# Cross-attention, self-attention and top-8 expert layer on 1024 tokens

A Trainium2 kernel in raw Bass, and a series of changes to it. Each change is traced through the code, then its result is given.

The kernel takes 1024 tokens as eight tiles of 128 and pipelines three stages over them: in one call `tile(i, j, m)`, cross-attention works on tile i, self-attention on tile j and expert routing on tile m, through 21 steps r. Each engine runs its own program; the tensor engine multiplies into the eight PSUM banks, and Activation and the vector engine copy the results out. For the self-attention and routing uses listed in `SS`, `sf` counts filled banks and `sd` counts drained ones; `spos` gives each use a fixed semaphore and position, eleven positions per tile on each of the two. In the last tile `LAST_BANK` spreads most of these uses over banks 0 to 5. After the tiles, an expert loop processes the scattered rows expert by expert.

## The inputs

The reference program's inputs, by name, type and shape:

~~~text
x: float32 [32, 32, 256]
ctx_512: float32 [32, 257, 64]
L0_xattn_Wq: float32 [2048, 256]
L0_xattn_w_kc_q: float32 [16, 128, 192]
L0_xattn_w_kc_kv: float32 [16, 128, 64]
L0_xattn_W_qr: float32 [16, 192, 64]
L0_xattn_W_kr: float32 [16, 64, 64]
L0_xattn_Wo: float32 [256, 2048]
L0_attn_wq_codes: float32 [256, 2048]
L0_attn_wq_scales: float32 [8, 2048]
L0_attn_bq: float32 [2048]
L0_attn_wk_codes: float32 [256, 2048]
L0_attn_wk_scales: float32 [8, 2048]
L0_attn_bk: float32 [2048]
L0_attn_wv_codes: float32 [256, 2048]
L0_attn_wv_scales: float32 [8, 2048]
L0_attn_bv: float32 [2048]
L0_attn_wo_codes: float32 [2048, 256]
L0_attn_wo_scales: float32 [64, 256]
L0_attn_bo: float32 [256]
L0_ffn_router_weight: float32 [64, 256]
L0_ffn_gate_up_proj: float32 [64, 256, 192]
L0_ffn_down_proj: float32 [64, 96, 256]
~~~

## The kernel

This version passes the check below. Parts that the changes do not touch are left out, as marked.

~~~python
import concourse.bass as bass
from concourse import mybir
from contextlib import ExitStack
B, S, D = 32, 32, 256
NL, DC, DQ, R = 257, 64, 192, 64
H, HD = 16, 128
F = H * HD
E, I, TOPK, CAP = 64, 96, 8, 128
P = 128
T = B * S // P
BT = P // S
DCH = D // P
HP = H // 2
ROWS = BT * H * S // P
RB = ROWS // BT
QC = DQ // 2
GH = 4
GROUPS = H // GH
NOSLOT = E * CAP
ROW = D + E + 1
YROWS = (T + 1) * P
NY = 4
FC = 2
XS = ["kt1", "kt2", "cT0", "kt3", "cT1", "hT", "kt0", "qa", "qb", "cT2", "cT3", "out"]
XSPLIT = ["kt1", "kt2", "kt3", "kt0", "qa", "qb"]
XNEXT = ("hT", "kt0", "qa", "qb")
X_AT = {2: ["kt1"], 6: ["kt2"], 7: ["cT0"], 8: ["kt3"], 11: ["cT1"], 12: ["hT"], 13: ["kt0"], 14: ["qa"],
        15: ["qb", "cT2"], 19: ["cT3"], 20: ["out"]}
X_LOW_AT = {3: ["kt1"], 7: ["kt2"], 9: ["kt3"], 14: ["kt0"], 15: ["qa"], 16: ["qb"]}
SS = ["hT", "wo", "q0", "q1", "q2", "q3", "k0", "rT", "k1", "k2", "log", "k3", "sc", "v0", "pos", "v1", "v2", "v3",
      "pv0", "pv1", "pv2", "pv3"]
BEFORE = ("wo", "rT", "log", "pos")
BEHIND = {0: ["wo0"], 1: ["wo1"], 2: ["wo2"], 3: ["hT", "wo3"], 4: ["q0"], 5: ["q1"], 6: ["q2", "q3"], 7: ["k0", "rT"],
          8: ["k1", "k2", "log"], 9: ["k3"], 10: ["sc"], 11: ["v0"], 12: ["pos", "v1"], 13: ["v2"], 16: ["v3"],
          17: ["pv0", "pv1"], 18: ["pv2"], 19: ["pv3"]}
ACT_BEHIND = {3: ["hT"], 7: ["rT"], 9: ["log"], 11: ["sc", "v0"], 12: ["v1"], 13: ["v2"], 16: ["v3"],
              17: ["pv0", "pv1"], 18: ["pv2"], 19: ["pv3"]}
DVE_BEHIND = {**BEHIND, 17: ["pv0"], 18: ["pv1", "pv2"]}
FILL_AT = {3: 28, 8: 16, 12: 110}
SPREAD_AT = {13: 0, 14: 1, 15: 2, 16: 3}
WS = 16.0
STEPS = ROWS + 5
PARTS = 16
FOLD_PARTS = (0, 0, 2, 3)
PART0 = [sum(FOLD_PARTS[:g]) for g in range(GROUPS + 1)]
TILE_PARTS = dict(zip((0, 2, 3, 5, 6, 8, 9, 11, 12, 14, 15), range(PART0[GROUPS], PARTS)))
NPB = 6
BUFFER = [u % 3 for u in range(PART0[GROUPS])]
BUFFER += [(PART0[GROUPS] % 3 + n) % NPB for n in range(PARTS - PART0[GROUPS])]
NEWTON = 3
NLINKS = 6 + 2 * NEWTON
XLINKS = 2 * BT
SLINKS = NLINKS + 5
RLINKS = NLINKS + 11
NB = 8
FREE = 1
def build(nc, x, ctx_in, Wq, kcq, kckv, Wqr, Wkr, Wo_x, codes, scales, bq, bk, bv, bo, rw, gup, dnp,
          rope_cos, rope_sin, out):
    f32, bf16, f16, u32 = mybir.dt.float32, mybir.dt.bfloat16, mybir.dt.float16, mybir.dt.uint32
    ALU, ACT, AX = mybir.AluOpType, mybir.ActivationFunctionType, mybir.AxisListType
    ctx = ExitStack()
    with ctx:
        def sb(name, shape, dt=f32):
            return ctx.enter_context(nc.sbuf_tensor(name, shape, dt))
        def sem(name):
            return ctx.enter_context(nc.semaphore(name))
        bank = [ctx.enter_context(nc.psum_tensor(f"bank{n}", [P, 512], f32)) for n in range(8)]
        XE = nc.dram_tensor("expert_rows", [E * CAP, ROW], f32, kind="Internal").ap()
        Y = [nc.dram_tensor(f"expert_sums{n}", [YROWS, D], f32, kind="Internal").ap() for n in range(NY)]
# ... lines 70 to 76 left out
        X = sb("X", [P, T, D])
        M = sb("M", [P, DCH, H * DC])
        N = sb("N", [P, HP, D])
# ... lines 80 to 89 left out
        C = sb("C", [P, BT, 3, DC])
        Ct = sb("Ct", [P, BT, 3, DC])
        Cr = sb("Cr", [P, BT, 3, 2, DC])
        KTh = sb("KTh", [P, 2, NL + 1], f16)
        KTl = sb("KTl", [P, 2, NL + 1], f16)
        h1 = sb("h1", [P, D])
        h1T = sb("h1T", [P, DCH, P])
        qspace = sb("qspace", [P, BT * HP * S])
        q2 = [qspace[:, n * (BT * HP * S // 2):(n + 1) * (BT * HP * S // 2)].bitcast(f16).rearrange("p (b c s) -> p b c s", b=BT, c=HP)
              for n in range(2)]
        pr = sb("pr", [P, 2 * RB, NL])
# ... lines 101 to 113 left out
        SPACE = 4 * 2048 + 2 * 256 + 2 * 512 + 2 * 512
        space = sb("space", [P, SPACE])
        at = [0]
        def cut(n, parts=P):
            a = at[0]
            at[0] += n
            assert at[0] <= SPACE
            return space[0:parts, a:a + n]
# ... lines 122 to 137 left out
        V = cut(F)
# ... lines 139 to 214 left out
        y_link, y_ready = sem("y_link"), sem("y_ready")
        passed = sem("passed")
        def alone(e):
            e.sem_inc(passed, 1)
        block = ctx.enter_context(nc.Block())
        XBANK = (bank[4], bank[5])
        SBANK = (bank[6], bank[7])
        def xpos(name, i, more=1):
            n, i = XS.index(name), i if name in XNEXT else i + 1
            return n % 2, i * (len(XS) // 2) + n // 2 + more
        def spos(name, j, more=1):
            name = name[:2] if name[:2] == "wo" else name
            n = SS.index(name)
            if name in BEFORE:
                j = j + 1
            return n % 2, j * (len(SS) // 2) + n // 2 + more
        LAST_BANK = {**{f"{w}{n}": n for w in "qk" for n in range(4)}, **{f"pv{n}": n for n in range(4)},
                     "v0": 4, "v1": 5, "v2": 4, "v3": 5, "wo": 4}
        LAST_USER = {"k0": "q0", "k1": "q1", "k3": "q3", "v3": "v1", "log": "hT"}
        LAST_FREE = ("q0", "q1", "q2", "q3", "v0", "v1", "pv0", "pv1", "pv2", "pv3")
        def sbank(name, j):
            name = name[:2] if name[:2] == "wo" else name
            if isinstance(j, int) and j == T - 1 and name in LAST_BANK:
                return bank[LAST_BANK[name]]
            return SBANK[SS.index(name) % 2]
        def high_count(name, i):
            return (i if name in XNEXT else i + 1) * len(XSPLIT) + XSPLIT.index(name) + 1
        def wait_pos(e, sems, pos):
            e.wait_ge(sems[pos[0]], pos[1] + (FREE if sems in (xd, sd) else 0))
        def part_of(w, u):
            return w[:, u // 2, 1024 * (u % 2):1024 * (u % 2) + 1024]
        def q_halves(name, parity, half, src):
            a = 4 * (name == "qb")
            dst = q2[parity][DC * half:DC * half + DC, :, a:a + 4, :].rearrange("p b c s -> p c b s")
            return dst, src[DC * parity:DC * parity + DC, :].rearrange("p (c b s) -> p c b s", c=4, b=BT)
        @block.sync
        def _(e):
            def load_fold_first(g):
# ... lines 253 to 294 left out
            def load_context(i):
                bs = bass.ds(i * BT, BT)
                for c in range(2):
                    e.dma_start(C[:, :, c, :], ctx_in[bs, c * P:(c + 1) * P, :].rearrange("b p d -> p b d")).then_inc(ctx_ld, 16)
                e.dma_start(C[:, :, 2, :], ctx_in[bs, 2 * P, :].unsqueeze(0).to_broadcast([P, BT, DC])).then_inc(ctx_ld, 16)
# ... lines 300 to 319 left out
            def load_expert(ex, n):
                e.dma_start(gu[:, n], gup[bass.ds(ex, 1)].rearrange("o (c p) f -> p (o c) f", p=P)).then_inc(ew_in[n], 16)
                e.dma_start(dn[:, n], dnp[bass.ds(ex, 1)].rearrange("o i d -> i (o d)")).then_inc(ew_in[n], 16)
            def load_rows(ex, n):
                e.dma_start(xe[:, n], XE[bass.ds(ex * CAP, CAP), :]).then_inc(xe_in[n], 16)
# ... lines 325 to 361 left out
        def _(e):
            links = [0]
            def link(ins):
                links[0] += 1
                ins.then_inc(pool_link, 1)
                e.wait_ge(pool_link, links[0])
            link(e.memset(ident[:, :], 0.0))
            e.affine_select(out=ident[:, :], in_=ident[:, :], compare_op=ALU.not_equal, fill=1.0, base=0,
                            pattern=[[-1, P]], channel_multiplier=1).then_inc(consts, 1)
            link(e.memset(ones16[:, :], 1.0))
            e.affine_select(out=before[:, :], in_=ones16[:, :], compare_op=ALU.is_gt, fill=0.0, base=0,
                            pattern=[[1, P]], channel_multiplier=-1).then_inc(consts, 1)
            link(e.iota(iota_i[:, :], pattern=[[1, E]], base=0, channel_multiplier=0))
# ... lines 375 to 380 left out
            def rope_products(i):
                if not isinstance(i, int) or i > 0:
                    e.wait_ge(roped, i * (2 * BT))
                e.wait_ge(ctx_ld, i * 48 + 48)
# ... lines 385 to 392 left out
            def rope_sums(i, b):
                e.wait_ge(rope_link, i * 3 + 3)
                if not isinstance(i, int) or i > 0:
                    e.wait_ge(summed, i * ROWS + (RB * (b + 1) - ROWS))
                    e.wait_ge(last_ready, i * BT + (b + 1 - BT))
# ... lines 398 to 412 left out
            def scattered(j):
                e.wait_ge(scat, j * (16 * TOPK) + 16 * TOPK)
                e.sem_inc(h3_free, 1)
# ... lines 416 to 418 left out
            def part_low(u):
                e.wait_ge(w_high, u + 1)
                e.tensor_tensor(part_of(Wl, u), parts[BUFFER[u]][:, 0], part_of(Wh, u), ALU.subtract).then_inc(w_done, 1)
            for u in range(PART0[GROUPS]):
                part_low(u)
            def tile(i, m, last=False):
                if m is not None and m >= 1:
                    scatter(m - 1, (4, 5))
                if not last:
                    rope_products(i + 1)
                if m is not None and m >= 1:
                    scatter(m - 1, (6, 7))
                for b in range(BT):
                    last_rows(i, b)
                    if b == 0 and m is not None and m >= 1:
                        scattered(m - 1)
                    if i == 0:
                        for r, u in TILE_PARTS.items():
                            if RB * b <= r < RB * (b + 1):
                                part_low(u)
                    if b == BT - 1 and m is not None:
                        scatter(m, (0, 1))
                    if not last:
                        rope_sums(i + 1, b)
                if m is not None:
                    scatter(m, (2, 3))
# ... lines 445 to 469 left out
        def _(e):
# ... lines 471 to 476 left out
            def part_high(u):
                e.wait_ge(w_mul, u + 1)
                e.copy(part_of(Wh, u), parts[BUFFER[u]][:, 0]).then_inc(w_high, 1)
# ... lines 480 to 489 left out
            def x_use(name, i):
                bk_, need = xpos(name, i)
                src = XBANK[bk_]
                e.wait_ge(xf[bk_], need)
                if name == "hT":
                    dst, s = h1T[:, :, :], src[:, 0:D].rearrange("p (c t) -> p c t", c=DCH)
                elif name in ("qa", "qb"):
                    for n in range(2):
                        dst, s = q_halves(name, n, n, src)
                        ins = e.copy(dst, s)
                    ins.then_inc(x_high, 1)
                    return
                elif name[:2] == "kt":
                    e.copy(KTh[:, int(name[2]) % 2, 0:NL], src[:, 0:NL]).then_inc(x_high, 1)
                    return
                else:
                    b = int(name[2])
                    dst, s = cT[:, :, S * b:S * b + S], src[:, 0:D].rearrange("p (c t) -> p c t", c=HP)
                e.copy(dst, s).then_inc(xd[bk_], 1)
# ... lines 509 to 519 left out
            def copy_row(i, r):
                e.wait_ge(transposed, i * ROWS + r + 1)
                if r >= 2:
                    e.wait_ge(summed, i * ROWS + r - 1)
                e.copy(pT[:, r % 2], bank[2][:, 0:2 * P].rearrange("p (c t) -> p c t", c=2)).then_inc(pt_ready, 1)
            def s_use(name, j):
# ... lines 526 to 533 left out
                elif name[0] == "v":
                    e.wait_ge(sf[bk_], need)
                    e.mul(V[:, 512 * int(name[1]):512 * int(name[1]) + 512], src[:, :], 1.0 / WS).then_inc(sd[bk_], 1)
                elif name[:2] == "pv":
                    e.wait_ge(sf[bk_], need)
# ... lines 539 to 547 left out
            def spread(j, q):
                e.wait_ge(sT_ready, j + 1)
                qs = slice(32 * q, 32 * q + 32)
                e.copy(diag[qs, :, qs], sT[qs]).then_inc(diag_ready, 1)
            def tile(i, j, m, last=False):
                def uses(names):
                    for name in names:
                        t = m if name in BEFORE else j
                        if t is not None:
                            s_use(name, t)
                for r in range(STEPS):
                    if i is not None:
                        if 2 <= r <= ROWS + 1:
                            copy_row(i, r - 2)
                        if r < ROWS:
                            exp_row(i, r)
                        for name in X_AT.get(r, ()):
                            if name in XNEXT and not last:
                                x_use(name, i + 1)
                            elif name not in XNEXT and name != "out":
                                x_use(name, i)
                        if isinstance(i, int) and i == 0 and r in TILE_PARTS:
                            part_high(TILE_PARTS[r])
                    if r == 13:
                        uses(ACT_BEHIND[r])
                    if j is not None and r in SPREAD_AT and (i is not None or SPREAD_AT[r] < 2):
                        spread(j, SPREAD_AT[r])
                    if r != 13:
                        uses(ACT_BEHIND.get(r, ()))
# ... lines 577 to 587 left out
            def expert_copy(ex, n):
                e.wait_ge(e_t, ex + 1)
                e.copy(xeT[:, n % 2], bank[n % 2][:, 0:D].rearrange("p (c t) -> p c t", c=DCH)).then_inc(e_tc, 1)
            def experts(j, last):
                for n in range(NB):
                    if not (last and n == NB - 1):
# ... lines 594 to 601 left out
        def _(e):
# ... lines 603 to 608 left out
            LINKS = {"x": (x_link, XLINKS), "s": (s_link, SLINKS), "r": (r_link, RLINKS), "n": (n_link, 0)}
# ... lines 610 to 614 left out
            def root_guess(var, y, t, which, base):
                link(e.tensor_scalar(var, var, 1e-5, None, ALU.add), which, base)
                link(e.tensor_scalar(t.bitcast(u32), var.bitcast(u32), 1, None, ALU.logical_shift_right), which, base)
                link(e.tensor_scalar(y.bitcast(u32), t.bitcast(u32), -1.0, float(0x5f3759df), ALU.mult, ALU.add), which, base)
# ... lines 619 to 646 left out
            def part_mul(u):
                e.wait_ge(w_in[BUFFER[u]], 80 * BUFFER[:u + 1].count(BUFFER[u]))
                e.scalar_tensor_tensor(parts[BUFFER[u]][:, 0], parts[BUFFER[u]][:, 0], WS, parts[BUFFER[u]][:, 1], ALU.mult, ALU.mult).then_inc(w_mul, 1)
# ... lines 650 to 679 left out
            def norm_root(which, base, mv, rs):
                root_guess(mv[:, 1:2], rs[:, 0:1], rs[:, 1:2], which, base)
                root_steps(mv[:, 1:2], rs[:, 0:1], rs[:, 1:2], which, base, (0,))
            def norm_apply(dst, t, which, base, mv, rs, ready):
                src = X[:, bass.ds(t, 1), :].rearrange("p o d -> p (o d)")
                root_steps(mv[:, 1:2], rs[:, 0:1], rs[:, 1:2], which, base, range(1, NEWTON))
                e.tensor_scalar(dst[:, 0:D], src, mv[:, 0:1], rs[:, 0:1], ALU.subtract, ALU.mult).then_inc(ready, 1)
            def x_low(name, i):
# ... lines 688 to 690 left out
                if name[:2] == "kt":
                    b = int(name[2]) % 2
                    ins = e.tensor_tensor(KTl[:, b, 0:NL], src[:, 0:NL], KTh[:, b, 0:NL], ALU.subtract)
                else:
                    for n in range(2):
# ... lines 696 to 698 left out
            def max_row(i, r):
                e.wait_ge(scored, i * ROWS + r + 1)
                s = r % (2 * RB)
                e.tensor_reduce(nmax[:, s:s + 1], bank[r % 2][:, 0:NL], AX.X, ALU.max, negate=True).then_inc(maxed, 1)
            def normalise(i, b):
                e.wait_ge(summed, i * ROWS + RB * (b + 1))
# ... lines 705 to 718 left out
            def softmax_sum(j):
                e.wait_ge(s_expd, j + 1)
                link(e.tensor_reduce(ssum[:, :], sS, AX.X, ALU.add), "s", j)
                link(e.reciprocal(sinv[:, :], ssum[:, :]), "s", j)
            def softmax_end(j):
                link(e.tensor_tensor(sS, sS, sinv[:, :].unsqueeze(2).to_broadcast([P, H, S]), ALU.mult), "s", j)
                e.transpose(sT, sS).then_inc(sT_ready, 1)
            def s_use(name, j):
                bk_, need = spos(name, j)
                src = sbank(name, j)
                if name[0] in "qk":
                    e.wait_ge(sf[bk_], need)
                    g, w = int(name[1]), int(name[0] == "k")
                    e.scalar_tensor_tensor((qS, kS)[w][:, 4 * g:4 * g + 4, :], src[:, :].rearrange("p (h t) -> p h t", h=4), 1.0 / WS,
                                           bqk[:, w, 4 * g:4 * g + 4].unsqueeze(2).to_broadcast([P, 4, P]), ALU.mult, ALU.add).then_inc(sd[bk_], 1)
                elif name == "sc":
# ... lines 735 to 739 left out
                    e.nop().then_inc(shifted, 1)
                elif name == "hT":
                    e.wait_ge(s_high, j * 5 + 1)
                    e.tensor_tensor(h2l, src[:, 0:D].rearrange("p (c t) -> p c t", c=DCH), h2h, ALU.subtract).then_inc(sd[bk_], 1)
                elif name[:2] == "pv":
                    g = int(name[2])
                    e.wait_ge(s_high, j * 5 + g + 2)
                    e.tensor_tensor(oTl[:, 4 * g:4 * g + 4, :], src[:, :].rearrange("p (h t) -> p h t", h=4),
                                    oTh[:, 4 * g:4 * g + 4, :], ALU.subtract).then_inc(sd[bk_], 1)
                elif name == "log":
                    e.wait_ge(sf[bk_], need)
                    e.tensor_copy(lg[:, :], src[:, 0:E]).then_inc(sd[bk_], 1)
# ... lines 752 to 755 left out
                    link(e.max_index(topi[:, :], top[:, :], lg[:, :]), "r", j)
                elif name == "pos":
                    e.wait_ge(sf[bk_], need)
                    link(e.tensor_tensor(sv[:, :], src[:, 0:E], slot0[:, :], ALU.add), "r", j)
                    e.scalar_tensor_tensor(sv2[:, :], src[:, 0:E], float(CAP), sv[:, :], ALU.is_lt, ALU.mult).then_inc(sd[bk_], 1)
                    e.wait_ge(sd[bk_], need + FREE)
            def counted(j):
                link(e.tensor_tensor(count[:, :], count[:, :], mask[:, :], ALU.add), "r", j)
            def chosen(j):
                link(e.tensor_copy(topf[:, :], topi[:, :]), "r", j)
                link(e.tensor_tensor(oh, iota_e[:, :].unsqueeze(1).to_broadcast([P, TOPK, E]),
                                     topf[:, :].unsqueeze(2).to_broadcast([P, TOPK, E]), ALU.is_equal), "r", j)
            def mark(j):
                with nc.allow_low_precision(reason="zeros and ones"):
                    e.tensor_reduce(mask[:, :], oh.rearrange("p k e -> p e k"), AX.X, ALU.add).then_inc(mask_ready, 1)
                e.wait_ge(mask_ready, j + 1)
            def weigh(j):
                e.wait_ge(e_ready, j * 2 + 2)
                link(e.reciprocal(einv[:, :], esum[:, :]), "r", j)
                link(e.tensor_scalar(h3[:, D:D + E], h3[:, D:D + E], einv[:, :], None, ALU.mult), "r", j)
                link(e.tensor_scalar(h3[:, D + E:ROW], h3[:, D + E:ROW], float(P), None, ALU.add), "r", j)
            def place(j):
                link(e.tensor_tensor(oh2, oh, sv2[:, :].unsqueeze(1).to_broadcast([P, TOPK, E]), ALU.mult), "r", j)
                link(e.tensor_reduce(slotf[:, :], oh2, AX.X, ALU.add), "r", j)
                e.tensor_scalar(slot[:, :], slotf[:, :], float(NOSLOT), None, ALU.add).then_inc(slot_ready, 1)
            def self_out(j):
                bk_, need = spos("wo", j)
                src = sbank("wo", j)
                e.wait_ge(sf[bk_], need)
                src2 = X[:, bass.ds(j, 1), :].rearrange("p o d -> p (o d)")
# ... lines 786 to 788 left out
            def add_obias(j):
                src2 = X[:, bass.ds(j, 1), :].rearrange("p o d -> p (o d)")
                e.wait_ge(h2_ready, j + 1)
                link(e.tensor_tensor(src2, src2, obias[:, :], ALU.add), "s", j)
            def obias_out():
                bk_, need = spos("wo", -1)
                e.wait_ge(sf[bk_], need)
                e.wait_ge(obias_in, 16)
                e.scalar_tensor_tensor(obias[:, :], SBANK[bk_][:, 0:D], 1.0 / WS, obias[:, :], ALU.mult, ALU.add).then_inc(sd[bk_], 1)
                e.wait_ge(sd[bk_], need + FREE)
            def self_out_norm(j):
                e.wait_ge(h3_free, j + FREE)
                norm_apply(h3, j, "r", j, mv2, rs2, h3_ready)
            def spread(j, q):
                e.wait_ge(sT_ready, j + 1)
                qs = slice(32 * q, 32 * q + 32)
                e.tensor_copy(diag[qs, :, qs], sT[qs]).then_inc(diag_ready, 1)
            def next_h1(i):
                e.tensor_scalar(h1[:, :], X[:, bass.ds(i, 1), :].rearrange("p o d -> p (o d)"),
                                mv0[:, bass.ds(i, 1), 0:1].rearrange("p o d -> p (o d)"), rs0[:, 0, bass.ds(i, 1)],
                                ALU.subtract, ALU.mult).then_inc(h1_ready, 1)
            def tile(i, j, m, last=False):
                done.clear()
                def uses(names):
                    for name in names:
                        t = m if name in BEFORE else j
                        if t is not None and name[:2] != "wo":
                            s_use(name, t)
                for r in range(STEPS):
                    if i is not None:
                        if r < ROWS:
                            max_row(i, r)
                        if r % RB == 2 and r > RB:
                            normalise(i, r // RB - 1)
                        for name in X_LOW_AT.get(r, ()):
                            if name not in XNEXT:
                                x_low(name, i)
                            elif not last:
                                x_low(name, i + 1)
                        if r == 8 and not last:
                            next_h1(i + 1)
                        if isinstance(i, int) and i == 0 and r in TILE_PARTS:
                            part_mul(TILE_PARTS[r])
                    if j is not None and r == 0:
                        x_out(j)
                        norm_root("s", j, mv1, rs1)
                    if j is not None and r == 1:
                        norm_apply(h2, j, "s", j, mv1, rs1, h2_ready)
                    if isinstance(j, int) and j == 0 and r == 4:
                        obias_out()
                    if j is not None and r == 5:
                        add_obias(j)
                    if m is not None and r == 4:
                        self_out(m)
                    if m is not None and r == 5:
                        norm_root("r", m, mv2, rs2)
                    if m is not None and r == 6:
                        self_out_norm(m)
                    if m is not None and r == 11 and i is not None:
                        mark(m)
                    uses(DVE_BEHIND.get(r, ()))
                    if i is None and j is not None and r == 12:
                        softmax_sum(j)
                        softmax_end(j)
                        for q in (2, 3):
                            spread(j, q)
                    if i is None and j is not None and r == 12:
                        weigh(m)
                    if m is not None and r == 12 and i is not None:
                        counted(m)
                    if i is not None and j is not None and r == 12:
                        softmax_sum(j)
                    if i is not None and j is not None and r == 13:
                        softmax_end(j)
                    if m is not None and r == 9:
                        chosen(m)
                        if i is None:
                            mark(m)
                        if i is None and j is None:
                            weigh(m)
                    if m is not None and r == 14 and i is not None:
                        weigh(m)
                    if m is not None and r == 15:
                        place(m)
                        if i is None:
                            counted(m)
                assert i is None or done["x"] == XLINKS, done
                assert j is None or done["s"] == SLINKS, done
                assert m is None or done["r"] == RLINKS, done
            e.sem_inc(h3_free, FREE)
            e.wait_ge(iotas, 2)
            e.wait_ge(rwT_ready, 3)
            e.tensor_copy(bvh[:, :], bvT[:, :]).then_inc(bv_split, 1)
            e.wait_ge(bv_split, 1)
            e.tensor_tensor(bvl[:, :], bvT[:, :], bvh[:, :], ALU.subtract).then_inc(bv_split, 1)
            next_h1(0)
            for name in ("kt0", "qa", "qb"):
                x_low(name, 0)
# ... lines 887 to 891 left out
            for j in range(1, T - 2):
                tile(j + 1, j, j - 1)
            tile(T - 1, T - 2, T - 3, last=True)
            tile(None, T - 1, T - 2)
            tile(None, None, T - 1)
# ... lines 897 to 906 left out
            def weighted(m, ex):
                e.tensor_copy(etok[:, m % 4:m % 4 + 1], xe[:, m, D + E:ROW])
                e.tensor_scalar(ye[:, m % 4], bank[4 + m % 2][:, 0:D], xe[:, m, bass.ds(ex + D, 1)], None, ALU.mult).then_inc(e_ye, 1)
            experts(0, True)
            for j in range(1, E // NB):
                experts(j, False)
# ... lines 913 to 924 left out
        def _(e):
# ... lines 926 to 956 left out
            for g in range(GROUPS):
# ... lines 958 to 960 left out
                for h in range(GH):
                    for c in range(2):
                        ins = e.matmul(bank[7][0:QC, (2 * h + c) * DC:(2 * h + c + 1) * DC], fqrT[:, h, c, :], fkrT[:, h, :], start=True, stop=True)
                ins.then_inc(f_g, 1)
                if g < GROUPS - 1:
# ... lines 966 to 973 left out
                for h in range(GH):
                    q = DC * (h % 2)
                    ins = e.matmul(bank[5][q:q + DC, (h // 2) * D:(h // 2 + 1) * D], fkv[g % 2][:, h, :], fWoT[:, h, :], start=True, stop=True)
                ins.then_inc(f_n, 1)
                e.wait_ge(f_qd, g + 1)
                for h in range(GH):
                    for c in range(DCH):
                        ins = e.matmul(bank[7][:, c * 256 + h * DC:c * 256 + (h + 1) * DC], fWq[g % 2][:, h, c * P:(c + 1) * P], fQ[:, h, :], start=True, stop=True)
                ins.then_inc(f_m, 1)
                if g < GROUPS - 1:
                    transposes(g + 1)
            e.wait_ge(f_md, GROUPS)
            e.wait_ge(f_na, GROUPS)
            def split(dst, terms, first=True, last=True):
                for n, (ah, al, bh, bl) in enumerate(terms):
                    e.matmul(dst, ah, bh, start=first and n == 0, stop=False)
                    e.matmul(dst, ah, bl, start=False, stop=False)
                    ins = e.matmul(dst, al, bh, start=False, stop=last and n == len(terms) - 1)
                return ins
            def x_use(name, i):
                bk_, need = xpos(name, i)
                dst = XBANK[bk_]
                e.wait_ge(xd[bk_], need - 1 + FREE)
                if name == "hT":
                    e.wait_ge(h1_ready, i + 1)
                    for c in range(DCH):
                        ins = e.transpose(dst[:, c * P:(c + 1) * P], h1[:, c * P:(c + 1) * P], ident[:, :])
                elif name in ("qa", "qb"):
                    wait_pos(e, xd, xpos("hT", i))
                    for n in range(4):
                        c = n + 4 * (name == "qb")
                        for k in range(DCH):
                            ins = e.matmul(dst[:, n * P:(n + 1) * P], M[:, k, c * P:(c + 1) * P], h1T[:, k, :], start=k == 0, stop=k == DCH - 1)
                elif name[:2] == "kt":
                    b = int(name[2])
                    e.wait_ge(roped, i * (2 * BT) + 2 * b + 2)
                    for c in range(3):
                        ins = e.transpose(dst[:, c * P:(c + 1) * P], Cr[:, b, c].rearrange("p t d -> p (t d)"), ident[:, :])
                elif name[:2] == "cT":
                    b = int(name[2])
                    e.wait_ge(on_ready, i * BT + b + 1)
                    for g in range(2):
                        ins = e.transpose(dst[:, g * P:(g + 1) * P], On[:, b % 2, 2 * g:2 * g + 2, :].rearrange("p r d -> p (r d)"), ident[:, :])
                else:
                    wait_pos(e, xd, xpos("cT3", i))
                    for c in range(HP):
                        ins = e.matmul(dst[:, 0:D], cT[:, c, :], N[:, c, :], start=c == 0, stop=c == HP - 1)
                ins.then_inc(xf[bk_], 1)
            def score_row(i, r):
# ... lines 1023 to 1028 left out
                Q = q2[r % 2][:, b, 4 * g:4 * g + 4, :].rearrange("p c s -> p (c s)")
                e.matmul(bank[r % 2][:, 0:NL], Q, KTh[:, b % 2, 0:NL], start=True, stop=False)
                e.matmul(bank[r % 2][:, 0:NL], Q, KTl[:, b % 2, 0:NL], start=False, stop=True).then_inc(scored, 1)
            def transpose_row(i, r):
                e.wait_ge(expd, i * ROWS + r + 1)
                e.wait_ge(pt_ready, i * ROWS + r)
                for c in range(2):
                    ins = e.transpose(bank[2][:, c * P:(c + 1) * P], pr[:, r % (2 * RB), c * P:(c + 1) * P], ident[:, :])
                ins.then_inc(transposed, 1)
            def sum_row(i, r):
                b = r // RB
                e.wait_ge(pt_ready, i * ROWS + r + 1)
                if r % RB == 0 and i * BT + b >= 1:
                    e.wait_ge(x_link, 2 * (i * BT + b) - 1)
                o = DC * (r % RB)
                for c in range(2):
                    ins = e.matmul(bank[3][:, o:o + DC], pT[:, r % 2, c, :], Cr[:, b, c, 0, :], start=c == 0, stop=c == 1)
                ins.then_inc(summed, 1)
            def s_use(name, j):
                bk_, need = spos(name, j)
                dst = sbank(name, j)
                last = isinstance(j, int) and j == T - 1
                if name == "log" and isinstance(j, int) and j == T - 2:
                    wait_pos(e, sd, spos("hT", j + 1))
                elif last and name in LAST_USER and name != "log":
                    wait_pos(e, sd, spos(LAST_USER[name], j))
                elif last and name in LAST_FREE:
                    pass
                elif last and name == "v2":
                    wait_pos(e, sd, spos("v0", j))
                    wait_pos(e, sd, spos("pos", j - 1))
                elif last and name[:2] == "wo":
                    wait_pos(e, sd, spos("pv" + name[2], j))
                elif name not in ("wo1", "wo2", "wo3"):
                    e.wait_ge(sd[bk_], need - 1 + FREE)
                if name in ("hT", "rT"):
                    e.wait_ge(h2_ready if name == "hT" else h3_ready, j + 1)
                    src = h2 if name == "hT" else h3
                    for c in range(DCH):
                        ins = e.transpose(dst[:, c * P:(c + 1) * P], src[:, c * P:(c + 1) * P], ident[:, :])
                elif name[0] in "qk":
                    wait_pos(e, sd, spos("hT", j))
                    w = 2 * (name[0] == "k")
                    for n in range(4):
                        h = 4 * int(name[1]) + n
                        ins = split(dst[:, n * P:(n + 1) * P], [(Wh[:, w + k, h * HD:(h + 1) * HD], Wl[:, w + k, h * HD:(h + 1) * HD],
                                                                 h2h[:, k, :], h2l[:, k, :]) for k in range(DCH)])
                elif name == "sc":
                    wait_pos(e, sd, spos("k3", j))
                    for h in range(H):
                        for q in range(4):
                            qs = slice(32 * q, 32 * q + 32)
                            ins = e.matmul(dst[qs, h * S:(h + 1) * S], qS[:, h, qs], kS[:, h, qs], start=True, stop=True, tile_position=(0, 32 * q))
                elif name[0] == "v":
                    o = 512 * int(name[1])
                    ins = split(dst[:, :], [(h2h[:, k, :], h2l[:, k, :], Wh[:, 4 + k, o:o + 512], Wl[:, 4 + k, o:o + 512])
                                            for k in range(DCH)])
                elif name[:2] == "pv":
                    e.wait_ge(diag_ready, j * 4 + 4)
                    wait_pos(e, sd, spos("v3", j))
                    for n in range(4):
                        h = 4 * int(name[2]) + n
                        ins = e.matmul(dst[:, n * P:(n + 1) * P], V[:, h * HD:(h + 1) * HD], diag[:, h, :], start=True, stop=True)
                elif name[:2] == "wo":
                    if name == "wo0" and not last:
                        wait_pos(e, sd, spos("pv3", j))
                    a = 4 * int(name[2])
                    ins = split(dst[:, 0:D], [(oTh[:, h, :], oTl[:, h, :], Wh[:, 6 + h // 8, (h % 8) * D:(h % 8 + 1) * D],
                                               Wl[:, 6 + h // 8, (h % 8) * D:(h % 8 + 1) * D]) for h in range(a, a + 4)],
                                first=a == 0, last=a == 12)
                elif name == "log":
                    wait_pos(e, sd, spos("rT", j))
                    for k in range(DCH):
                        ins = e.matmul(dst[:, 0:E], h3T[:, k, :], rwT[:, k, :], start=k == 0, stop=k == DCH - 1)
                elif name == "pos":
                    e.wait_ge(mask_ready, j + 1)
                    e.matmul(dst[:, 0:E], before[:, :], mask[:, :], start=True, stop=False)
                    ins = e.matmul(dst[:, 0:E], ones16[:, :], count[:, :], start=False, stop=True)
                if name not in ("wo0", "wo1", "wo2"):
                    ins.then_inc(sf[bk_], 1)
            def fill(n):
                for _ in range(n):
                    e.matmul(bank[3][:, 0:256], KTh[:, 0, 0:P], KTh[:, 1, 0:256], start=True, stop=True)
            def obias_sum(name):
                bk_, need = spos("wo", -1)
                dst = SBANK[bk_]
                if name == "wo0":
                    e.wait_ge(sd[bk_], need - 1 + FREE)
                    e.wait_ge(w_done, PARTS)
                    e.wait_ge(bv_split, 2)
                a = 4 * int(name[2])
                ins = split(dst[:, 0:D], [(bvh[:, h:h + 1].to_broadcast([P, P]), bvl[:, h:h + 1].to_broadcast([P, P]),
                                           Wh[:, 6 + h // 8, (h % 8) * D:(h % 8 + 1) * D],
                                           Wl[:, 6 + h // 8, (h % 8) * D:(h % 8 + 1) * D]) for h in range(a, a + 4)],
                            first=a == 0, last=a == 12)
                if name == "wo3":
                    ins.then_inc(sf[bk_], 1)
            def skip(name, j):
                bk_, need = spos(name, j)
                e.wait_ge(sd[bk_], need - 1 + FREE)
                e.sem_inc(sf[bk_], 1)
                e.sem_inc(sd[bk_], 1)
            def x_skip(name, i):
                bk_, need = xpos(name, i)
                e.wait_ge(xd[bk_], need - 1 + FREE)
                e.sem_inc(xf[bk_], 1)
                e.sem_inc(xd[bk_], 1)
            def tile(i, j, m, last=False):
                def uses(names):
                    for name in names:
                        t = m if name[:2] == "wo" or name in BEFORE else j
                        if t is not None:
                            s_use(name, t)
                        elif name[:2] == "wo" and isinstance(j, int) and j == 0:
                            obias_sum(name)
                        elif name not in ("wo0", "wo1", "wo2") and (j is not None or m is not None):
                            skip(name, m + 1 if j is None else j - 1)
                for r in range(STEPS):
                    if i is not None:
                        if r < ROWS:
                            score_row(i, r)
                        if 2 <= r <= ROWS + 1:
                            transpose_row(i, r - 2)
                        if 3 <= r <= ROWS + 2:
                            sum_row(i, r - 3)
                        for name in X_AT.get(r, ()):
                            if name not in XNEXT:
                                x_use(name, i)
                            elif not last:
                                x_use(name, i + 1)
                            else:
                                x_skip(name, i + 1)
                    if i is None and j is not None and r == 17:
                        fill(8)
                    uses(BEHIND.get(r, ()))
                    if i is None and j is None and r in FILL_AT:
                        fill(FILL_AT[r])
            for name in XS:
                (x_use(name, 0) if name in XNEXT else x_skip(name, -1))
            tile(0, None, None)
            tile(1, 0, None)
            for j in range(1, T - 2):
                tile(j + 1, j, j - 1)
            tile(T - 1, T - 2, T - 3, last=True)
            tile(None, T - 1, T - 2)
            tile(None, None, T - 1)
            def expert_t(j, n):
                e.wait_ge(xe_in[n], j * 16 + 16)
                for c in range(DCH):
                    ins = e.transpose(bank[n % 2][:, c * P:(c + 1) * P], xe[:, n, c * P:(c + 1) * P], ident[:, :])
                ins.then_inc(e_t, 1)
            def expert_gate_up(j, n):
                e.wait_ge(ew_in[n], j * 32 + 32)
                e.wait_ge(e_tc, j * NB + n + 1)
                for half in range(2):
# ... lines 1184 to 1187 left out
            def expert_down(j, n, before_that):
                e.wait_ge(e_h, before_that + 1)
                if not isinstance(before_that, int) or before_that >= 2:
                    e.wait_ge(e_ye, before_that - 1)
                e.matmul(bank[4 + n % 2][:, 0:D], hh[:, n % 2], dn[:, n], start=True, stop=True).then_inc(e_dn, 1)
            def experts(j, first, last):
                for n in range(NB):
                    if n < NB - 1:
                        expert_t(j, n + 1)
                    elif not last:
                        expert_t(j + 1, 0)
                    expert_gate_up(j, n)
                    if not (first and n == 0):
                        expert_down(j, (n - 1) % NB, j * NB + n - 1)
            expert_t(0, 0)
            experts(0, True, False)
            for j in range(1, E // NB - 1):
                experts(j, False, False)
            experts(E // NB - 1, False, True)
            expert_down(E // NB - 1, NB - 1, E - 1)
_NAMES = ["x", "ctx_512", "L0_xattn_Wq", "L0_xattn_w_kc_q", "L0_xattn_w_kc_kv", "L0_xattn_W_qr", "L0_xattn_W_kr",
# ... lines 1209 to 1219 left out
def kernel(**inputs):
# ... lines 1221 to 1225 left out
    def give(name, a):
        arrays[name + "_dram"] = a
        aps[name] = nc.dram_tensor(name + "_dram", a.shape, mybir.dt.from_np(a.dtype), kind="ExternalInput").ap()
# ... lines 1229 to 1234 left out
    out = nc.dram_tensor("out_dram", [B * S, D], mybir.dt.float32, kind="ExternalOutput").ap()
# ... lines 1236 to 1240 left out
~~~

## The check

Each version is built for the chip and then run in the instruction-level simulator with its race detector on. The run must end, and the outputs must be finite and agree with the reference within bounds. A version can fail by a data race (a PSUM bank conflict among them), a semaphore race, a deadlock, NaN or inf, wrong values, a read of memory that it has not written, or a refusal by the build. The simulator fills memory that was never written with NaN and refuses most reads of bytes that still belong to an earlier tile.

## Change 1, to the kernel above

~~~diff
--- before.py
+++ after.py
@@ -852,7 +852,7 @@
                         softmax_end(j)
                         for q in (2, 3):
                             spread(j, q)
-                    if i is None and j is not None and r == 12:
+                    if i is None and m is not None and r == 12:
                         weigh(m)
                     if m is not None and r == 12 and i is not None:
                         counted(m)
@@ -864,8 +864,6 @@
                         chosen(m)
                         if i is None:
                             mark(m)
-                        if i is None and j is None:
-                            weigh(m)
                     if m is not None and r == 14 and i is not None:
                         weigh(m)
                     if m is not None and r == 15:
~~~

In the vector engine's `tile`, the change moves `weigh(m)` for the final call `tile(None, None, T - 1)` from r == 9, after `mark(m)`, to r == 12, after the use of "pos". Two things are to be checked: whether every wait on `r_link` still stands for the instruction it is meant to follow, and whether `weigh` finishes its writes to `h3` before `slot_ready` lets the scatter read them.

`weigh` makes three `link` calls with "r", and "pos" makes one, for `sv`. In `tile(None, None, T - 1)` the three now follow that one. All `link` calls with "r" stand in the vector engine's own program, and `assert m is None or done["r"] == RLINKS` fixes 12 + 11 = 23 of them per tile; the diff moves three and drops none. `einv`, the scaling of `h3` and the `P` addition still follow each other in order, and `sv2` still follows `sv`.

"pos" needs nothing from `weigh`. The tensor engine's "pos" waits `mask_ready` for 8, which `mark(7)` raises at r == 9, and it reads `mask` and `count`. So the use at r == 12 returns, and `weigh` runs after it.

`weigh` writes `h3[:, 256:320]` and `h3[:, 320:321]` through `link`, so the engine waits for each write. `place` comes at r == 15 with two more links before the instruction that raises `slot_ready`. Both column groups are therefore complete by then. The "rT" transposes read only columns 0 to 255.

Verdict: it passes the check.

Result: the version passed the check.

## Change 2, on top of change 1

~~~diff
--- before.py
+++ after.py
@@ -230,8 +230,7 @@
             return n % 2, j * (len(SS) // 2) + n // 2 + more
         LAST_BANK = {**{f"{w}{n}": n for w in "qk" for n in range(4)}, **{f"pv{n}": n for n in range(4)},
                      "v0": 4, "v1": 5, "v2": 4, "v3": 5, "wo": 4}
-        LAST_USER = {"k0": "q0", "k1": "q1", "k3": "q3", "v3": "v1", "log": "hT"}
-        LAST_FREE = ("q0", "q1", "q2", "q3", "v0", "v1", "pv0", "pv1", "pv2", "pv3")
+        LAST_USER = {**{f"k{n}": f"q{n}" for n in range(4)}, "v2": "v0", "v3": "v1", "rT": "wo", "log": "hT"}
         def sbank(name, j):
             name = name[:2] if name[:2] == "wo" else name
             if isinstance(j, int) and j == T - 1 and name in LAST_BANK:
@@ -844,16 +843,16 @@
                         norm_root("r", m, mv2, rs2)
                     if m is not None and r == 6:
                         self_out_norm(m)
-                    if m is not None and r == 11 and i is not None:
+                    if m is not None and r == 11:
                         mark(m)
-                    uses(DVE_BEHIND.get(r, ()))
+                        if i is None:
+                            weigh(m)
                     if i is None and j is not None and r == 12:
                         softmax_sum(j)
                         softmax_end(j)
                         for q in (2, 3):
                             spread(j, q)
-                    if i is None and m is not None and r == 12:
-                        weigh(m)
+                    uses(DVE_BEHIND.get(r, ()))
                     if m is not None and r == 12 and i is not None:
                         counted(m)
                     if i is not None and j is not None and r == 12:
@@ -862,8 +861,6 @@
                         softmax_end(j)
                     if m is not None and r == 9:
                         chosen(m)
-                        if i is None:
-                            mark(m)
                     if m is not None and r == 14 and i is not None:
                         weigh(m)
                     if m is not None and r == 15:
@@ -1046,15 +1043,14 @@
                 bk_, need = spos(name, j)
                 dst = sbank(name, j)
                 last = isinstance(j, int) and j == T - 1
-                if name == "log" and isinstance(j, int) and j == T - 2:
+                if name == "rT" and isinstance(j, int) and j == T - 2:
+                    wait_pos(e, sd, spos("wo", j))
+                elif name == "log" and isinstance(j, int) and j == T - 2:
                     wait_pos(e, sd, spos("hT", j + 1))
-                elif last and name in LAST_USER and name != "log":
+                elif last and name in LAST_USER and name not in ("rT", "log"):
                     wait_pos(e, sd, spos(LAST_USER[name], j))
-                elif last and name in LAST_FREE:
+                elif last and name in LAST_BANK:
                     pass
-                elif last and name == "v2":
-                    wait_pos(e, sd, spos("v0", j))
-                    wait_pos(e, sd, spos("pos", j - 1))
                 elif last and name[:2] == "wo":
                     wait_pos(e, sd, spos("pv" + name[2], j))
                 elif name not in ("wo1", "wo2", "wo3"):
~~~

The change rewrites `LAST_USER`, drops `LAST_FREE`, gives "rT", "k2" and "v2" other waits near the last tile, and reorders `mark`, `weigh` and the softmax calls on the vector engine. Two things are to be checked: whether increments of each `sd` semaphore by different engines still arrive in the order their waits assume, and whether the vector engine's new order leaves every wait reachable.

In `tile(None, T - 1, T - 2)`, j is 7 and m is 6. On `sd[1]`, with `FREE` added, "wo" of 6 makes 79, "q1" 80, "q3" 81, "rT" of 6 makes 82 and "k2" of 7 makes 83. Activation drains "rT"; the vector engine drains "k2". Earlier "k2" waited `need - 1 + FREE`, 82, so its drain followed that of "rT". Now `LAST_USER` sends it to "q2" on `sd[0]`.

The tensor engine can then finish "k2" while Activation still copies "rT", and the vector engine's drain of "k2" can itself lift `sd[1]` from 81 to 82. "log" comes next and waits 82 by `wait_pos(e, sd, spos("rT", j))`. Either engine can meet that wait, so `h3T` can be read unfilled.

The vector engine's order holds: `mark` at r == 11 precedes "pos", and `softmax_sum` needs only Activation's "sc". A second fault, "v2" no longer waiting for "pos" on `sd[0]`, arises from r == 12 on, after "log" at r == 8. The count on `sd[1]` races first.

Verdict: it fails with a semaphore race.

Result: the version failed with a semaphore race.

~~~text
SemaphoreRace: DVE (I-4667) increments semaphore 194:s_drained1 from 82 to 83 and is not ordered after PE (I-10434)'s wait for it >= 82, which can be met by Activation (I-2665) (incremented it to 82) and also by this update: on hardware the wait may pass after either.
~~~

## Change 3, to the kernel above

~~~diff
--- before.py
+++ after.py
@@ -1106,9 +1106,6 @@
                     ins = e.matmul(dst[:, 0:E], ones16[:, :], count[:, :], start=False, stop=True)
                 if name not in ("wo0", "wo1", "wo2"):
                     ins.then_inc(sf[bk_], 1)
-            def fill(n):
-                for _ in range(n):
-                    e.matmul(bank[3][:, 0:256], KTh[:, 0, 0:P], KTh[:, 1, 0:256], start=True, stop=True)
             def obias_sum(name):
                 bk_, need = spos("wo", -1)
                 dst = SBANK[bk_]
@@ -1158,11 +1155,7 @@
                                 x_use(name, i + 1)
                             else:
                                 x_skip(name, i + 1)
-                    if i is None and j is not None and r == 17:
-                        fill(8)
                     uses(BEHIND.get(r, ()))
-                    if i is None and j is None and r in FILL_AT:
-                        fill(FILL_AT[r])
             for name in XS:
                 (x_use(name, 0) if name in XNEXT else x_skip(name, -1))
             tile(0, None, None)
~~~

The change deletes `fill` and its calls, so the tensor engine no longer issues the extra matmuls into `bank[3]` during the last two `tile` calls. Two things are to be checked: whether no later instruction depends on what `fill` wrote to `bank[3]`, and whether the uses that followed `fill` are ordered against other engines by semaphores alone.

Each matmul of `fill` writes `bank[3][:, 0:256]` from two slices of `KTh`, with `start=True` and no `then_inc`, so no count contains it. At r == 17 it fell between "k3" and "pv3" of tile 7, which `LAST_BANK` puts in `bank[3]`. "pv3" writes all 512 columns by four matmuls with `start=True` and replaces whatever is there. The calls in the last `tile` came after "wo3", which waits for the drain of "pv3". No use takes an operand from `fill`.

"pv0" and "pv1" follow at r == 17. They wait `diag_ready` for 7 * 4 + 4 = 32 and `sd[1]` for 87, the drain of "v3". Banks 0 to 3 last held "k0" to "k3". "sc" already waited for 84 on `sd[1]`, which includes the drains of "k2" and "k3", and for `need - 1 + FREE`, 84 on `sd[0]`, which includes those of "k0" and "k1", so those reads are over.

In the last call, `skip` waits on `sd`, "rT" also on `h3_ready`, "log" on the drain of "rT" and "pos" on `mask_ready`. These waits hold at any speed of the tensor engine.

Verdict: it passes the check.

Result: the version passed the check.

## Change 4, on top of change 3

~~~diff
--- before.py
+++ after.py
@@ -852,7 +852,7 @@
                         softmax_end(j)
                         for q in (2, 3):
                             spread(j, q)
-                    if i is None and j is not None and r == 12:
+                    if i is None and m is not None and r == 12:
                         weigh(m)
                     if m is not None and r == 12 and i is not None:
                         counted(m)
@@ -864,8 +864,6 @@
                         chosen(m)
                         if i is None:
                             mark(m)
-                        if i is None and j is None:
-                            weigh(m)
                     if m is not None and r == 14 and i is not None:
                         weigh(m)
                     if m is not None and r == 15:
@@ -1090,7 +1088,7 @@
                         h = 4 * int(name[2]) + n
                         ins = e.matmul(dst[:, n * P:(n + 1) * P], V[:, h * HD:(h + 1) * HD], diag[:, h, :], start=True, stop=True)
                 elif name[:2] == "wo":
-                    if name == "wo0" and not last:
+                    if name == "wo0":
                         wait_pos(e, sd, spos("pv3", j))
                     a = 4 * int(name[2])
                     ins = split(dst[:, 0:D], [(oTh[:, h, :], oTl[:, h, :], Wh[:, 6 + h // 8, (h % 8) * D:(h % 8 + 1) * D],
~~~

The change moves the final tile's `weigh(m)` from r == 9 to r == 12 and makes "wo0" wait for "pv3" in the last tile too. Two things are to be checked: whether `sd` can reach the "pv3" count for T - 1 without anything that follows "wo0", and whether `weigh` at its new place still precedes every reader of the `h3` columns it writes.

`spos("pv3", 7)` is `sd[1]` at 7 * 11 + 10 + 1 = 88, so the new wait asks for 89 with `FREE`. "wo" of tile 7 owns the next position on that semaphore, and "wo0" stands at r == 0 of `tile(None, None, T - 1)`. The 88 positions before it belong to uses issued in earlier calls; "pv3" itself is issued at r == 19 of the call before. The vector engine drains it at its own r == 19, after `s_high` reaches 7 * 5 + 5 = 40, and its first need of "wo" is `self_out` at r == 4 of the last call. So 89 is reached without "wo0" or anything behind it.

`weigh(7)` writes `h3` columns 256 to 320, each write through `link`, which makes the engine wait. It now stands at r == 12; `place`, which raises `slot_ready`, stands at r == 15 in the same program. "rT" reads columns 0 to 255. "pos", now ahead of `weigh`, depends on `mask_ready`, raised by `mark` at r == 9. Every consumer of the weights still follows them.

Verdict: it passes the check.

Result: the version passed the check.

## Change 5, on top of change 4

~~~diff
--- before.py
+++ after.py
@@ -1088,7 +1088,7 @@
                         h = 4 * int(name[2]) + n
                         ins = e.matmul(dst[:, n * P:(n + 1) * P], V[:, h * HD:(h + 1) * HD], diag[:, h, :], start=True, stop=True)
                 elif name[:2] == "wo":
-                    if name == "wo0":
+                    if name == "wo0" and not last:
                         wait_pos(e, sd, spos("pv3", j))
                     a = 4 * int(name[2])
                     ins = split(dst[:, 0:D], [(oTh[:, h, :], oTl[:, h, :], Wh[:, 6 + h // 8, (h % 8) * D:(h % 8 + 1) * D],
~~~

The change restores `and not last` to the "wo0" condition, so in the last tile "wo0" waits for "pv0" but no longer for "pv3". Two things are to be checked: whether each "wo" part's own "pv" wait covers the slices of `oTh` and `oTl` it reads, and whether all earlier reads of `bank[4]` are finished before "wo0" writes it.

"wo0" to "wo3" of tile 7 each read four heads of `oTh` and `oTl`, from `a = 4 * int(name[2])`. `wait_pos(e, sd, spos("pv" + name[2], j))` gives them 88 on `sd[0]`, 88 on `sd[1]`, 89 on `sd[0]` and 89 on `sd[1]`. Those increments ride on the vector engine's subtract, which waits `s_high` for `j * 5 + g + 2`, reads the same four heads of `oTh` and writes them in `oTl`. One increment therefore covers both slices, and "wo0" has no use for heads 12 to 15.

`sbank("wo", 7)` is `bank[4]`, which held "v0" and "v2" of tile 7 and, before them, cross-attention uses. Activation reads "v0" at r == 11, "v2" at 13 and "v3" at 16. Every "pv" waits for the drain of "v3", 87 on `sd[1]`, and the Trainium skill (PSUM — Partial Sum Buffer) gives ScalarE and VectorE strict FIFO queues, so Activation's earlier reads are over. The vector engine's `x_low` reads precede its drain of "pv0", which "wo0" awaits.

Verdict: it passes the check.

Result: the version passed the check.
